# A change to a kernel

A Trainium2 kernel in raw Bass. Each change is traced through the code before it is run; then its result is given, and at the end why.

## The inputs

From the reference program:

~~~python
kernel_name = 'mk_seq_postln_d1_jaxref_r4_5f08f1'
~~~

The reference program's inputs, by name, type and shape:

~~~text
L0_attn_x: float32 [2, 2048, 256]
L0_attn_w_in: float32 [256, 1288]
L0_attn_conv_w: float32 [768, 4]
L0_attn_conv_b: float32 [768]
L0_attn_dt_bias: float32 [8]
L0_attn_a_log: float32 [8]
L0_attn_d_skip: float32 [8]
L0_attn_norm_w: float32 [512]
L0_attn_w_out: float32 [512, 256]
L0_attn_w_fc: float32 [256, 1024]
L0_attn_w_proj: float32 [1024, 256]
L0_ffn_w1_w: float32 [1024, 256]
L0_ffn_w1_s: float32 [1024]
L0_ffn_w2_w: float32 [1024, 256]
L0_ffn_w2_s: float32 [1024]
L0_ffn_h1_w: float32 [1024, 1024]
L0_ffn_h1_s: float32 [1024]
L0_ffn_h2_w: float32 [1024, 1024]
L0_ffn_h2_s: float32 [1024]
L0_ffn_w3_w: float32 [256, 1024]
L0_ffn_w3_s: float32 [256]
~~~

## The kernel

This version passes the check below. Parts that the changes do not touch are left out, as marked.

~~~python
from contextlib import ExitStack
import concourse.bass as bass
from concourse import mybir
F32 = mybir.dt.float32
F32R = mybir.dt.float32r
I32 = mybir.dt.int32
BF16 = mybir.dt.bfloat16
ALU = mybir.AluOpType
ACT = mybir.ActivationFunctionType
AX = mybir.AxisListType
P = 128
TILE = 512
CH = TILE // P
D = 256
KD = D // P
INNER = 512
KI = INNER // P
HEADS = 8
# ... lines 19 to 23 left out
PROJ = 2 * INNER + 2 * P + HEADS
HID = 4 * D
KH = HID // P
EPS_OUT = 1.1920929e-07
EPS_GATE = 1e-05
EPS_LN = 1e-05
LOW_BITS = 0xFFF
FAR = 1e30
CONV_ORDER = (4, 0, 1, 2, 3, 5)
TURN_XN = CH - 2
def pre_items(c):
# ... lines 35 to 43 stand in the diff
def dve_items(more):
    order = ["yoff0", "ydiag0"]
    order += ["yT0", "yoff1", "ydiag1"] + ["xnT0", "xnT1"] * more + ["wo0"]
    order += ["yT1", "yoff2", "ydiag2", "wo1"] + ["dtv"] * more
    order += ["yT2", "yoff3", "ydiag3", "wo2"]
    return order + ["yT3", "wo3", "hT0", "hT1"]
def hi_items(order):
# ... lines 51 to 57 stand in the diff
TAIL = orders([f"fc{j}" for j in range(3, KH)], [])
ACT_BANKS, DVE_BANKS = 2, 3
assert len(LOOP[0]) % ACT_BANKS == 0 and len(LOOP[1]) % DVE_BANKS == 0
# ... lines 61 to 68 left out
        self.orders = orders
        self.first = [sum(len(o[n]) for o in before) for n in range(3)]
        self.base = [f + len(o) * i for f, o in zip(self.first, orders)]
    def act(self, name):
        return self.base[0] + self.orders[0].index(name)
# ... lines 74 to 84 left out
def post_ln_block(nc, x, w_in, conv_w, conv_b, dt_bias, a_log, d_skip, norm_w, w_out, w_fc, w_proj,
                  w_ffn, s1, s2, sh1, sh2, s3, out, seq_len):
    N = x.shape[0]
    TILES = N // TILE
# ... lines 89 to 96 left out
    w_last = Where(LAST, 0, (HEAD, FIRST) + (LOOP,) * (TILES - 2))
    w_tail = Where(TAIL, 0, (HEAD, FIRST) + (LOOP,) * (TILES - 2) + (LAST,))
    ctx = ExitStack()
    with ctx:
        def sb(name, shape, dt=F32, into=ctx):
            return into.enter_context(nc.sbuf_tensor(name, shape, dt))
        def sem(name):
            return ctx.enter_context(nc.semaphore(name))
# ... lines 105 to 131 left out
        banks = [ctx.enter_context(nc.psum_tensor(f"bank{i}", [P, 512], F32)) for i in range(8)]
        raw = nc.dram_tensor("ffn_raw", (P, FFN_WORDS), F32, kind="Internal").ap()
        x1_dram = nc.dram_tensor("x1_rows", (N, D), F32, kind="Internal").ap()
        ident, ones = sb("ident", [P, P]), sb("ones", [P, P])
        eps = sb("eps", [P, 4])
        lowsum = sb("lowsum", [P, TILES * CHECKS])
        w_in_hi, w_in_lo = sb("w_in_hi", [P, KD, PROJ], F32R), sb("w_in_lo", [P, KD, PROJ], F32R)
# ... lines 139 to 143 left out
        s_masks = sem("masks_ready")
# ... lines 145 to 147 left out
        s_wlo = sem("weight_lo_ready")
# ... lines 149 to 156 left out
        a_ctx = ctx.enter_context(ExitStack())
        A = lambda name, shape, dt=F32: sb(name, shape, dt, a_ctx)
        tri_le = A("tri_le", [P, P])
        tri_gt = A("tri_gt", [P, P])
        tri_mid = A("tri_mid", [P, P])
        ident_b, never = A("ident_b", [P, P], BF16), A("never", [P, P], BF16)
        own_head, own_chunk = A("own_head", [P, HEADS]), A("own_chunk", [P, CH])
        keep = A("keep", [P, TILES], I32)
        w_out_hi, w_out_lo = A("w_out_hi", [P, KI, D], F32R), A("w_out_lo", [P, KI, D], F32R)
        w_fc_hi, w_fc_lo = A("w_fc_hi", [P, KD, HID], F32R), A("w_fc_lo", [P, KD, HID], F32R)
        w_pj_hi, w_pj_lo = A("w_pj_hi", [P, KH, D], F32R), A("w_pj_lo", [P, KH, D], F32R)
        conv_w_sb, conv_b_sb = A("conv_w_sb", [P, MC, TAPS]), A("conv_b_sb", [P, MC])
        dt_bias_b, neg_a, dskip_b = A("dt_bias_b", [P, HEADS]), A("neg_a", [P, HEADS]), A("dskip_b", [P, HEADS])
        norm_w_sb, a_log_b = A("norm_w_sb", [P, KI]), A("a_log_b", [P, HEADS])
        x_res = A("x_res", [P, CH, D])
        junk = A("junk", [P, INNER])
        xn = A("xn", [P, CH, D])
        xnT_hi, xnT_lo = A("xnT_hi", [P, KD, TILE], F32R), A("xnT_lo", [P, KD, TILE], F32R)
# ... lines 175 to 181 stand in the diff
        a = a4[:, 0, :]
        dec = A("dec", [P, 3, CH * HEADS])
        stat = A("stat", [P, 9, CH])
# ... lines 185 to 187 left out
        to_l, from_s = A("to_l", [P, HEADS, P], F32R), A("from_s", [P, CH, P], F32R)
        E = A("E", [P, 2, HEADS, P])
        GB = A("GB", [P, 2, 2 * P])
        xt, u, ud, y = (A(n, [P, 2, INNER]) for n in ("xt", "u", "ud", "y"))
        S = A("S", [P, 2, INNER])
# ... lines 193 to 197 left out
        MB = 3
# ... lines 199 to 204 left out
        st_bank = banks[5]
        pj_banks = banks[6:8]
        staged = [(xp[:].rearrange("p m n -> p (m n)")[:, 0:KD * PROJ], w_in_hi, w_in_lo, w_in),
# ... lines 208 to 212 left out
        s_xres = sem("x_kept")
        s_rsx = sem("x_rstd_ready")
        s_xn = sem("xn_ready")
        s_xh = sem("x_plus_h_ready")
        s_hst = sem("h_rms_step")
        s_EG = sem("decayed_scores_ready")
        s_ai = sem("act_item_ready")
        s_ad = sem("act_item_drained")
        s_di = sem("dve_item_ready")
        s_dd = sem("dve_item_drained")
# ... lines 223 to 228 stand in the diff
        s_start = sem("halo_and_state_cleared")
        s_own = sem("own_masks_ready")
        s_chi = sem("sum_hi_ready")
        s_clo = sem("sum_lo_ready")
# ... lines 233 to 244 left out
        s_cum = sem("sums_to_chunk_middle_ready")
# ... lines 246 to 255 left out
        s_sum = sem("low_bits_summed")
        s_as = sem("act_step")
# ... lines 258 to 264 stand in the diff
                def load_x(t, at):
                    ge(sp, s_xn, CH * t)
# ... lines 267 to 316 left out
                tile(i, i * ROWS, None, (i - 2) * ROWS, i * PIECE, i * PIECE + PART, None)
                store_x1(TILES - 2, (TILES - 2) * ROWS)
# ... lines 319 to 325 stand in the diff
                sp.wait_ge(s_x1o, 16 * (TILES - 1) + 1)
                sp.dma_start(x_in[:], rows(x1_dram, 0)).then_inc(s_x1i, 16)
                store_x1(TILES - 1, (TILES - 1) * TILE * D)
            @block.tensor
            def _(pe):
                def three(o, hi, lo, rhi, rlo, first, last):
                    pe.matmul(o, lo, rhi, start=first, stop=False, skip_group_check=True)
                    pe.matmul(o, hi, rlo, start=False, stop=False, skip_group_check=True)
                    return pe.matmul(o, hi, rhi, start=False, stop=last, skip_group_check=True)
                def act_item(w, name):
                    pe.wait_ge(s_ad, w.act(name) + 1)
                    return banks[w.act_bank(name)]
                def dve_item(w, name):
                    pe.wait_ge(s_dd, w.dve(name) + 1)
                    return banks[w.dve_bank(name)]
                def dve_drained(w, name):
                    pe.wait_ge(s_dd, w.dve(name) + 1 + DVE_BANKS)
                def turn_xn(w, t):
                    pe.wait_ge(s_xn, CH * t + CH)
                    for k in range(KD):
                        b = dve_item(w, f"xnT{k}")
                        for c in range(CH):
                            last = pe.transpose(b[:, c * P:(c + 1) * P], xn[:, c, k * P:(k + 1) * P], ident[:])
                        last.then_inc(s_di, 1)
                def xbc(w, m):
                    b = act_item(w, f"xbc{m}")
                    cols = slice(INNER + m * P, INNER + (m + 1) * P)
                    for k in range(KD):
                        last = three(b[:], w_in_hi[:, k, cols], w_in_lo[:, k, cols],
# ... lines 355 to 372 stand in the diff
                    tok = slice(c * P, (c + 1) * P)
# ... lines 374 to 385 stand in the diff
                    b = act_item(w, f"xt{c}")
                    pe.wait_ge(s_xc, MC * i + MC - 1)
                    for m in range(KI):
                        last = pe.transpose(b[:, m * P:(m + 1) * P], xc[:, m, tok], ident[:])
                    last.then_inc(s_ai, 1)
                def turn_b(w, i, c):
                    tok = slice(c * P, (c + 1) * P)
# ... lines 393 to 395 left out
                    pe.matmul(b[:, 0:P], xc[:, KI, tok], xc[:, KI + 1, tok], start=True, stop=True,
                              skip_group_check=True).then_inc(s_ai, 1)
                def exponents(w, i, c):
                    for n, name in enumerate(("dlo", "dhi")):
                        b = act_item(w, f"{name}{c}")
                        if c == 0 and n == 0:
                            pe.wait_ge(s_dop, 2 * i + 2)
                        src = to_l[:, n * 4:n * 4 + 4, :].rearrange("p h l -> p (h l)")
                        pe.matmul(b[:], from_s[:, c, :], src, start=True, stop=False)
# ... lines 405 to 415 stand in the diff
                    pe.wait_ge(s_sup, CH * i + c + 1)
                    pe.matmul(b[:], xc[:, KI + 1, tok], S[:, c % 2, :], start=True, stop=True).then_inc(s_di, 1)
                    b = dve_item(w, f"ydiag{c}")
                    pe.wait_ge(s_EG, CH * i + c + 1)
                    pe.wait_ge(s_u, 3 * (CH * i + c) + 2)
                    for n in range(HEADS):
# ... lines 422 to 427 stand in the diff
                    pe.wait_ge(s_y, CH * i + c + 1)
                    for k in range(KI):
                        last = pe.transpose(b[:, k * P:(k + 1) * P], y[:, c % 2, k * P:(k + 1) * P], ident[:])
                    last.then_inc(s_di, 1)
                def out_rows(w, i, c):
                    b = dve_item(w, f"wo{c}")
                    dve_drained(w, f"yT{c}")
                    for k in range(KI):
                        last = three(b[:, 0:D], yT_hi[:, k, :], yT_lo[:, k, :],
                                     w_out_hi[:, k, :], w_out_lo[:, k, :], k == 0, k == KI - 1)
                    last.then_inc(s_di, 1)
                def turn_h(w):
                    for k in range(KD):
                        b = dve_item(w, f"hT{k}")
                        dve_drained(w, f"wo{CH - 1}")
                        for c in range(CH):
                            last = pe.transpose(b[:, c * P:(c + 1) * P], h[:, c, k * P:(k + 1) * P], ident[:])
                        last.then_inc(s_di, 1)
                def fc(w, j, turned=None):
# ... lines 447 to 449 left out
                    cols = slice(j * P, (j + 1) * P)
                    for k in range(KD):
                        last = three(b[:], w_fc_hi[:, k, cols], w_fc_lo[:, k, cols],
                                     hT_hi[:, k, :], hT_lo[:, k, :], k == 0, k == KD - 1)
                    last.then_inc(s_ai, 1)
                def proj(i, j):
# ... lines 456 to 458 left out
                    for c in range(CH):
                        tok = slice(c * P, (c + 1) * P)
                        o = pj_banks[c // 2][:, (c % 2) * D:(c % 2 + 1) * D]
                        last = three(o, m_hi[:, j % MB, tok], m_lo[:, j % MB, tok], w_pj_hi[:, j, :],
                                     w_pj_lo[:, j, :], j == 0 and c % 2 == 0, j == KH - 1)
                    last.then_inc(s_pj, 1)
                def iteration(w, i, mlp, more):
                    turn_x(w, i, 0)
# ... lines 467 to 473 stand in the diff
                    main(w, i, 0)
                    if mlp:
# ... lines 476 to 495 left out
                    out_rows(w, i, 0)
# ... lines 497 to 504 stand in the diff
                        fc(w, 7)
                    turn_x(w, i, 3)
                    if mlp:
                        proj(i - 1, 6)
                    turn_b(w, i, 3)
                    if more:
                        xbc(w, 4)
                        xbc(w, 0)
# ... lines 513 to 519 stand in the diff
                    main(w, i, 3)
                    if more:
                        xbc(w, 1)
                        xbc(w, 2)
                    out_rows(w, i, 2)
                    if more:
                        xbc(w, 3)
                        xbc(w, 5)
                    turn_y(w, i, 3)
                    if more:
                        z_rows(w, 0)
# ... lines 531 to 537 stand in the diff
                        z_rows(w, 3)
                    fc(w, 0, w)
                    fc(w, 1)
                    fc(w, 2)
# ... lines 542 to 556 stand in the diff
                with pe.Fori(2, TILES - 1) as i:
                    iteration(w_loop(i), i, True, True)
                iteration(w_last, TILES - 1, True, False)
# ... lines 560 to 566 left out
            def _(act):
                LOG_EXP = "natural_log_exp_and_others"
                act.sem_inc(s_ad, ACT_BANKS)
                X_STEPS, DT_STEPS = CH + 1, 2
                C_STEPS, H_STEPS = 2 * CH, CH + 1
                def item(w, name):
                    act.wait_ge(s_ai, w.act(name) + 1)
                    return banks[w.act_bank(name)]
                def hi_part(w, name, dst):
                    act.wait_ge(s_di, w.dve(name) + 1)
                    nc.scalar.activation(dst, banks[w.dve_bank(name)][:], ACT.Copy).then_inc(s_hi, 1)
                def x_rms(step, t):
# ... lines 579 to 583 left out
                    nc.scalar.activation(rsx, lnx, ACT.Exp, scale=-0.5).then_inc(s_rsx, 1)
# ... lines 585 to 587 left out
                def xbc(w, t, m):
                    b = item(w, f"xbc{m}")
                    if m == CONV_ORDER[0]:
                        ge(act, s_halo, t)
# ... lines 592 to 600 stand in the diff
                    step.link(nc.scalar.activation(e_dt, ab_dt, ACT.Exp, scale=-1.0))
                    nc.scalar.activation(ln_dt, e_dt, ACT.Ln, bias=eps[:, 2:3]).then_inc(s_dtl, 1)
                def z_silu(w, t, c):
                    b = item(w, f"z{c}")
                    if c == 0:
                        ge(act, s_y, CH * t)
                    nc.scalar.activation(z_s[:, c, :], b[:], ACT.Silu).then_inc(s_ad, 1)
# ... lines 608 to 612 left out
                def rows(w, i, c):
# ... lines 614 to 616 left out
                    nc.scalar.activation(xt[:, c % 2, :], b[:], ACT.Copy).then_inc(s_ad, 1)
                def scores(w, i, c):
                    b = item(w, f"gb{c}")
                    if c >= 2:
                        act.wait_ge(s_si, CH * i + c - 1)
                        act.wait_ge(s_EG, CH * i + c - 1)
                    nc.scalar.activation(GB[:, c % 2, :], b[:, 0:2 * P], ACT.Copy).then_inc(s_ad, 1)
                def decays(w, i, c):
                    for half, name in enumerate(("dlo", "dhi")):
                        b = item(w, f"{name}{c}")
                        if c >= 2:
                            act.wait_ge(s_di, w.dve(f"ydiag{c - 2}") + 1)
                        dst = E[:, c % 2, half * 4:half * 4 + 4, :].rearrange("p h l -> p (h l)")
                        nc.scalar.activation(dst, b[:], ACT.Exp).then_inc(s_ad, 1)
                def sums_hi(t):
                    act.wait_ge(s_cum, t + 1)
                    ge(act, s_dop, 2 * t)
                    for dst, r in ((cum_l, slice(0, P // 2)), (cum_s, slice(P // 2, P))):
                        nc.scalar.activation(dst[r, :], st_bank[r, 0:P], ACT.Copy).then_inc(s_chi, 1)
                def gate_rms(step, w, i, c):
# ... lines 637 to 641 left out
                    nc.scalar.activation(rsy[:, c:c + 1], lny[:, c:c + 1], ACT.Exp, scale=-0.5).then_inc(s_rsy, 1)
# ... lines 643 to 661 left out
                def fc(w, t, j):
# ... lines 663 to 665 left out
                    nc.scalar.activation(m_fc[:, j % 2, :], b[:], ACT.Relu).then_inc(s_ad, 1)
                def fc_square(w, t, j):
                    m = m_fc[:, j % 2, :]
                    act.wait_ge(s_ad, w.act(f"fc{j}") + 1 + ACT_BANKS)
# ... lines 670 to 673 left out
                    nc.scalar.activation(m_hi[:, j % MB, :], m, ACT.Copy).then_inc(s_mh, 1)
                def iteration(w, i, before, more):
                    mlp = before is not None
# ... lines 677 to 679 left out
                    if mlp:
# ... lines 681 to 689 stand in the diff
                    if more:
                        x_rms(step, i + 1)
                    low_sum(i, 0)
                    if mlp:
# ... lines 694 to 713 left out
                    gate_rms(step, w, i, 0)
# ... lines 715 to 722 stand in the diff
                    rows(w, i, 3)
                    if mlp:
# ... lines 725 to 769 left out
                act.preload_act_table_set(LOG_EXP)
# ... lines 771 to 783 stand in the diff
                        softplus(step, w)
                    if j % 2:
# ... lines 786 to 789 left out
                        nc.scalar.activation(flat3(staged[n][1]), staged[n][0], ACT.Copy).then_inc(s_whi, 1)
# ... lines 791 to 795 left out
                act.wait_ge(s_wlo, len(staged))
# ... lines 797 to 808 left out
            def _(pool):
                pool.memset(ident[:], 0.0).then_inc(s_masks, 1)
                pool.memset(ones[:], 1.0).then_inc(s_masks, 1)
# ... lines 812 to 818 stand in the diff
                pool.affine_select(out=tri_le[:], in_=ones[:], compare_op=ALU.is_ge, fill=0.0, base=0,
                                   pattern=[[1, P]], channel_multiplier=-1).then_inc(s_masks, 1)
                pool.affine_select(out=tri_gt[:], in_=ones[:], compare_op=ALU.is_gt, fill=0.0, base=0,
                                   pattern=[[-1, P]], channel_multiplier=1).then_inc(s_masks, 1)
                pool.affine_select(out=half, in_=ones[:], compare_op=ALU.is_ge, fill=0.0, base=P // 2 - 1,
                                   pattern=[[0, P]], channel_multiplier=-1).then_inc(s_masks, 1)
                pool.memset(rsv[:], 0.0).then_inc(s_masks, 1)
                pool.wait_ge(s_masks, MASKS - 3)
                nc.gpsimd.tensor_copy(ident_b[:], ident[:]).then_inc(s_masks, 1)
                nc.gpsimd.tensor_scalar(never[:], tri_le[:], -1.0, FAR, ALU.add, ALU.mult).then_inc(s_masks, 1)
                nc.gpsimd.tensor_tensor(tri_mid[:], tri_le[:], half, ALU.subtract).then_inc(s_masks, 1)
                for n in range(1, len(staged)):
                    st, hi, lo, _ = staged[n]
                    pool.wait_ge(s_wlo, n)
                    pool.wait_ge(s_whi, n + 1)
                    nc.gpsimd.tensor_tensor(flat3(lo), st, flat3(hi).bitcast(F32), ALU.subtract).then_inc(s_wlo, 1)
                bc = lambda ap: ap.unsqueeze(2).broadcast_to([P, HEADS, HDIM])
                heads = lambda ap: ap.rearrange("p (h d) -> p h d", h=HEADS)
                def decay_operands(w, t):
                    pool.wait_ge(s_clo, 2 * t + 2)
                    if w is None:
                        pool.wait_ge(s_own, 4)
                        pool.wait_ge(s_wlo, len(staged))
                    else:
                        pool.wait_ge(s_ai, w.act(f"dhi{CH - 1}") + 1)
                    nc.gpsimd.tensor_tensor(
                        to_l[:], cum_l[:].bitcast(F32).unsqueeze(1).broadcast_to([P, HEADS, P]),
                        own_head[:].unsqueeze(2).broadcast_to([P, HEADS, P]), ALU.mult).then_inc(s_dop, 1)
                    nc.gpsimd.tensor_tensor(
                        from_s[:], cum_s[:].bitcast(F32).unsqueeze(1).broadcast_to([P, CH, P]),
                        own_chunk[:].unsqueeze(2).broadcast_to([P, CH, P]), ALU.mult).then_inc(s_dop, 1)
# ... lines 850 to 853 left out
                def m_lo_part(t, j):
                    pool.wait_ge(s_mh, KH * t + j + 1)
                    nc.gpsimd.tensor_tensor(m_lo[:, j % MB, :], m_fc[:, j % 2, :], m_hi[:, j % MB, :].bitcast(F32),
                                            ALU.subtract).then_inc(s_ml, 1)
                def rows(w, i, c):
                    b = c % 2
                    hs = slice(c * HEADS, (c + 1) * HEADS)
                    pool.wait_ge(s_ad, w.act(f"xt{c}") + 1 + ACT_BANKS)
                    if c >= 2:
                        pool.wait_ge(s_si, CH * i + c - 1)
                    nc.gpsimd.tensor_tensor(heads(u[:, b, :]), heads(xt[:, b, :]), bc(dt[:, hs]),
# ... lines 865 to 871 stand in the diff
                        pool.wait_ge(s_rsy, CH * i + c - 1)
                        pool.wait_ge(s_di, w.dve(f"yT{c - 2}") + 1)
                    nc.gpsimd.tensor_tensor(heads(y[:, b, :]), heads(xt[:, b, :]), bc(dskip_b[:]),
                                            ALU.mult).then_inc(s_u, 1)
# ... lines 876 to 881 stand in the diff
                    rows(w, i, 0)
                    if mlp:
                        m_lo_part(i - 1, 2)
                    decay_state(i, 0)
                    rows(w, i, 1)
                    if mlp:
                        m_lo_part(i - 1, 4)
                    decay_state(i, 1)
                    if norm:
                        x1_rstd(i - 2)
                    rows(w, i, 2)
                    if mlp:
                        m_lo_part(i - 1, 6)
                    decay_state(i, 2)
                    rows(w, i, 3)
                    decay_state(i, 3)
                    m_lo_part(i, 0)
                    if more:
                        decay_operands(w, i + 1)
# ... lines 901 to 911 left out
            def _(dve):
                dve.sem_inc(s_dd, DVE_BANKS)
# ... lines 914 to 916 left out
                per_chunk = lambda ap: ap.unsqueeze(1).broadcast_to([P, CH, HEADS])
                chunks = lambda ap: ap.rearrange("p (c h) -> p c h", c=CH)
                F_STEPS = MC * (TAPS - 2) + 4
                CM_STEPS = CH + 1
                def item(w, name):
                    dve.wait_ge(s_di, w.dve(name) + 1)
                    return banks[w.dve_bank(name)]
# ... lines 924 to 927 left out
                def norm_x(t):
                    dve.wait_ge(s_rsx, t + 1)
                    for c in range(CH):
                        nc.vector.tensor_scalar(xn[:, c, :], x_in[:, c, :], rsx[:, c:c + 1], None,
                                                ALU.mult).then_inc(s_xn, 1)
# ... lines 933 to 935 left out
                def taps(step, w, t, ms):
                    marks = {}
                    for tap in range(TAPS - 1):
                        for m in ms:
                            if tap == 0:
                                dve.wait_ge(s_ad, w.act(f"xbc{m}") + 1 + ACT_BANKS)
                            else:
                                step.wait(marks[m])
                            ins = nc.vector.scalar_tensor_tensor(out=xc[:, m, :], in0=xp[:, m, tap:tap + TILE],
                                                                 scalar=conv_w_sb[:, m, tap:tap + 1],
                                                                 in1=xc[:, m, :], op0=ALU.mult, op1=ALU.add)
                            if tap == TAPS - 2:
# ... lines 948 to 957 stand in the diff
                    step.link(nc.vector.tensor_tensor(r_dt, e_dt, c_dt, ALU.subtract))
                    step.link(nc.vector.tensor_tensor(l_dt, ln_dt, r_dt, ALU.add))
                    step.link(nc.vector.scalar_tensor_tensor(out=dt, in0=v_dt, scalar=0.0, in1=l_dt,
                                                             op0=ALU.max, op1=ALU.add))
                    nc.vector.tensor_tensor(a4[:].rearrange("p r (c h) -> p r c h", c=CH),
                                            chunks(dt).unsqueeze(1).broadcast_to([P, 4, CH, HEADS]),
                                            neg_a[:].unsqueeze(1).unsqueeze(1).broadcast_to([P, 4, CH, HEADS]),
                                            ALU.mult).then_inc(s_a, 1)
                def sums_lo(t):
                    dve.wait_ge(s_chi, 2 * t + 2)
                    for n, dst in enumerate((cum_l, cum_s)):
                        r = slice(n * 64 + 32, n * 64 + 64)
                        nc.vector.tensor_tensor(dst[r, :], st_bank[r, 0:P], dst[r, :].bitcast(F32),
                                                ALU.subtract).then_inc(s_clo, 1)
                def halo(t):
                    dve.wait_ge(s_cv, MC * t + MC)
                    k = keep[:, bass.ds(t, 1)].unsqueeze(2).broadcast_to([P, MC, HALO])
                    nc.vector.tensor_tensor(xp[:, :, 0:HALO].bitcast(I32), xp[:, :, TILE:].bitcast(I32), k,
                                            ALU.bitwise_and).then_inc(s_halo, 1)
                def scores(w, i, c):
                    dve.wait_ge(s_ad, w.act(f"dhi{c}") + 1 + ACT_BANKS)
                    e = E[:, c % 2, :, :]
                    nc.vector.tensor_tensor(e, e, GB[:, c % 2, 0:P].unsqueeze(1).broadcast_to([P, HEADS, P]),
                                            ALU.mult).then_inc(s_EG, 1)
                def main(step, w, i, c):
                    yc, hs = y[:, c % 2, :], slice(c * HEADS, (c + 1) * HEADS)
                    b = item(w, f"yoff{c}")
                    dve.wait_ge(s_u, 3 * (CH * i + c) + 3)
                    nc.vector.tensor_tensor(heads(tmp[:]), heads(b[:]),
                                            dec[:, 0, hs].unsqueeze(2).broadcast_to([P, HEADS, HDIM]),
                                            ALU.mult).then_inc(s_dd, 1)
                    b = item(w, f"ydiag{c}")
                    step.link(nc.vector.tensor_tensor(yc, yc, b[:], ALU.add))
                    nc.vector.tensor_tensor(tmp[:], tmp[:], yc, ALU.add).then_inc(s_dd, 1)
# ... lines 992 to 1049 left out
                def iteration(w, i, before, more, norm):
                    mlp = before is not None
# ... lines 1052 to 1077 left out
                    if mlp:
                        m_lo_part(i - 1, 7)
# ... lines 1080 to 1086 stand in the diff
                        taps(step, w, i + 1, (4, 0))
                    yT(w, 2)
# ... lines 1089 to 1114 left out
                dve.wait_ge(s_masks, MASKS)
                nc.vector.reduce_sum(own_head[:], ident[:].rearrange("p (j h) -> p h j", h=HEADS),
                                     AX.X).then_inc(s_own, 1)
                nc.vector.tensor_reduce(own_chunk[:], ident[:].rearrange("p (r c h) -> p c r h", c=CH, h=HEADS),
                                        AX.XY, ALU.add).then_inc(s_own, 1)
# ... lines 1120 to 1125 stand in the diff
                xnT(w)
                dve.wait_ge(s_stage[1], 16)
                dve.wait_ge(s_params, 96)
                for k in range(KI):
                    part = staged[1][0][:, k * D:(k + 1) * D]
                    nc.vector.tensor_scalar(part, part, norm_w_sb[:, k:k + 1], None, ALU.mult).then_inc(s_nw, 1)
                dve.wait_ge(s_wlo, 1)
                nc.vector.memset(xp[:, :, 0:HALO], 0.0).then_inc(s_start, 1)
# ... lines 1134 to 1140 stand in the diff
                dt_and_a(step, 0)
                taps(step, w, 0, (3, 5))
# ... lines 1143 to 1200 left out
        with nc.Block() as block:
# ... lines 1202 to 1226 left out
            def _(pe):
                def act_item(i, n):
                    pe.wait_ge(s_gd, NBA * i + n + 1)
                    return g_bank(n)
                def dve_item(i, n):
                    pe.wait_ge(s_td, NBD * i + KD + n + 1)
                    return t_bank(KD + n)
                def turn(t):
                    pe.wait_ge(s_x1i, 16 * t + 16)
                    for k in range(KD):
                        b = dve_item(t, k - KD)
                        for c in range(CH):
                            last = pe.transpose(b[:, c * P:(c + 1) * P], x1_in[:, c, k * P:(k + 1) * P], ident[:])
                        last.then_inc(s_ti, 1)
                def tile(i, exact, more, first):
                    def two(o, w, hi, lo, first, last, rows_out=False):
                        for n, v in enumerate((lo, hi)):
                            ww, vv = (w, v) if exact else (w.bitcast(F32), v.bitcast(F32))
                            a_, b_ = (vv, ww) if rows_out else (ww, vv)
                            ins = pe.matmul(o, a_, b_, start=first and n == 0, stop=last and n == 1,
                                            skip_group_check=True)
                        return ins
                    pe.wait_ge(s_td, NBD * i + KD + B_DVE_BANKS)
                    for j in range(KH):
                        cols = slice(j * P, (j + 1) * P)
                        for w, b, s in ((w1_sb, act_item(i, j), s_gi), (w2_sb, dve_item(i, j), s_ti)):
                            for k in range(KD):
                                last = two(b[:], w[:, k, cols], x1T_hi[:, k, :], x1T_lo[:, k, :], k == 0, k == KD - 1)
# ... lines 1255 to 1312 left out
                    def item(n):
                        act.wait_ge(s_gi, NBA * i + n + 1)
                        return g_bank(n)
# ... lines 1316 to 1453 left out
~~~

## The check

Each version is built for the chip and then run in the instruction-level simulator with its race detector on. The run must end, and the outputs must be finite and agree with the reference within bounds. A version can fail by a data race, a semaphore race, a deadlock, NaN or inf, wrong values, a read of memory that it has not written, or a refusal by the build. The simulator fills memory that was never written with NaN and refuses most reads of bytes that still belong to an earlier tile.

## Change 1, to the kernel above

~~~diff
--- before.py
+++ after.py
@@ -35,9 +35,9 @@
     return [f"{n}{c}" for n in ("xt", "gb", "dlo", "dhi")]
 def act_items(mlp, more):
     fcs = lambda *js: [f"fc{j}" for j in js]
-    order = ["xt0", "gb0", "cums", "dlo0", "dhi0"]
+    order = ["xt0", "gb0", "dlo0", "dhi0"]
     order += fcs(3) * mlp + pre_items(1) + fcs(4) * mlp
-    order += fcs(5) * mlp + pre_items(2) + fcs(6) * mlp + ["dt"] * more
+    order += fcs(5) * mlp + pre_items(2) + fcs(6) * mlp
     order += fcs(7) * mlp + ["xt3", "gb3"] + ["xbc4", "xbc0"] * more + ["dlo3", "dhi3"]
     order += ["xbc1", "xbc2", "xbc3", "xbc5", "z0", "z1", "z2", "z3"] * more
     return order + fcs(0, 1, 2)
@@ -51,7 +51,7 @@
     return [n for n in order if "T" in n]
 def orders(act, dve):
     return act, dve, hi_items(dve)
-HEAD = orders(["dt"] + [f"xbc{m}" for m in CONV_ORDER] + [f"z{c}" for c in range(CH)], ["xnT0", "xnT1", "dtv"])
+HEAD = orders([f"xbc{m}" for m in CONV_ORDER] + [f"z{c}" for c in range(CH)], ["xnT0", "xnT1", "dtv"])
 FIRST = orders(act_items(False, True), dve_items(True))
 LOOP = orders(act_items(True, True), dve_items(True))
 LAST = orders(act_items(True, False), dve_items(False))
@@ -175,7 +175,7 @@
         xp = A("xp", [P, MC, HALO + TILE])
         xc = A("xc", [P, MC, TILE])
         z_s = A("z_s", [P, CH, INNER])
-        dtT = A("dtT", [P, TILE])
+        w_dt = A("w_dt", [P, KD, 2 * HEADS], F32R)
         sm = A("sm", [P, 8, CH * HEADS])
         v_dt, ab_dt, e_dt, ln_dt, c_dt, r_dt, l_dt, dt = (sm[:, i, :] for i in range(8))
         a4 = A("a4", [P, 4, CH * HEADS])
@@ -223,6 +223,10 @@
         s_hi = sem("activation_hi_ready")
         s_dtl = sem("dt_log_ready")
         s_a = sem("a_ready")
+        s_dec = sem("chunk_decays_ready")
+        s_tot = sem("chunk_totals_ready")
+        s_vdt = sem("dt_bias_step")
+        s_wdt = sem("dt_weights_ready")
         s_cv = sem("conv_ready")
         s_xc = sem("xc_ready")
         s_halo = sem("halo_kept")
@@ -258,7 +262,7 @@
         s_ds = sem("dve_step")
         def m_split(eng, t, j):
             eng.wait_ge((s_ml, s_mld)[j % 2], KH // 2 * t + j // 2 + 1)
-        MASKS = 16
+        MASKS = 15
         with nc.Block() as block:
             @block.sync
             def _(sp):
@@ -319,7 +323,7 @@
                 for n, v in enumerate((s1, s2, sh1, sh2)):
                     sp.dma_start(scale[:, n, :], v).then_inc(s_par, 16)
                 sp.wait_ge(s_raw, 16 * TILES)
-                sp.wait_ge(s_ai, w_last.act("cums") + 1)
+                sp.wait_ge(s_ai, w_last.act("xt0") + 1)
                 load_ffn(sp, "w1", w1_sb, s_w[0])
                 load_ffn(sp, "w2", w2_sb, s_w[1])
                 sp.wait_ge(s_xn, CH * TILES)
@@ -355,18 +359,15 @@
                                      xnT_hi[:, k, :], xnT_lo[:, k, :], k == 0, k == KD - 1)
                     last.then_inc(s_ai, 1)
                 def dt_rows(w):
-                    b = act_item(w, "dt")
+                    b = dve_item(w, "dtv")
                     dve_drained(w, "xnT1")
-                    cols = slice(PROJ - HEADS, PROJ)
-                    for k in range(KD):
-                        last = three(b[0:HEADS, :], w_in_hi[:, k, cols], w_in_lo[:, k, cols],
-                                     xnT_hi[:, k, :], xnT_lo[:, k, :], k == 0, k == KD - 1)
-                    last.then_inc(s_ai, 1)
-                def turn_dt(w):
-                    b = dve_item(w, "dtv")
-                    pe.wait_ge(s_ad, w.act("dt") + 1 + ACT_BANKS)
                     for c in range(CH):
-                        last = pe.transpose(b[:, c * P:(c + 1) * P], dtT[:, c * P:(c + 1) * P], ident[:])
+                        tok, o = slice(c * P, (c + 1) * P), b[:, c * 2 * HEADS:(c + 1) * 2 * HEADS]
+                        for k in range(KD):
+                            pe.matmul(o, xnT_hi[:, k, tok], w_dt[:, k, :], start=c == 0 and k == 0, stop=False,
+                                      skip_group_check=True)
+                            last = pe.matmul(o[:, 0:HEADS], xnT_lo[:, k, tok], w_dt[:, k, 0:HEADS], start=False,
+                                             stop=c == CH - 1 and k == KD - 1, skip_group_check=True)
                     last.then_inc(s_di, 1)
                 def z_rows(w, c):
                     b = act_item(w, f"z{c}")
@@ -374,12 +375,6 @@
                     for k in range(KD):
                         last = three(b[:], xnT_hi[:, k, tok], xnT_lo[:, k, tok],
                                      w_in_hi[:, k, 0:INNER], w_in_lo[:, k, 0:INNER], k == 0, k == KD - 1)
-                    last.then_inc(s_ai, 1)
-                def sums_of_a(w, i):
-                    b = act_item(w, "cums")
-                    pe.wait_ge(s_a, i + 1)
-                    for n, tri in enumerate((tri_le, tri_gt, ones)):
-                        last = pe.matmul(b[:, n * CH * HEADS:(n + 1) * CH * HEADS], tri[:], a, start=True, stop=True)
                     last.then_inc(s_ai, 1)
                 def turn_x(w, i, c):
                     tok = slice(c * P, (c + 1) * P)
@@ -405,11 +400,14 @@
                         pe.matmul(b[:].rearrange("p (h l) -> p h l", l=P), ident_b[:],
                                   never[:].unsqueeze(1).broadcast_to([P, 4, P]), start=False,
                                   stop=True).then_inc(s_ai, 1)
-                def sums_to_middle(t):
+                def sums(t):
                     pe.wait_ge(s_a, t + 1)
                     pe.wait_ge(s_sup, CH * t + 1)
-                    pe.matmul(st_bank[:, 0:P], a4[:].rearrange("p r n -> p (r n)"), tri_mid[:], start=True,
-                              stop=True).then_inc(s_cum, 1)
+                    pe.matmul(st_bank[:, 0:P], a4[:].rearrange("p r n -> p (r n)"), tri_mid[:], start=True, stop=True)
+                    for n, tri in enumerate((tri_le, tri_gt)):
+                        last = pe.matmul(st_bank[:, P + n * CH * HEADS:P + (n + 1) * CH * HEADS], tri[:], a, start=True,
+                                         stop=True)
+                    last.then_inc(s_cum, 1)
                 def main(w, i, c):
                     tok = slice(c * P, (c + 1) * P)
                     b = dve_item(w, f"yoff{c}")
@@ -422,6 +420,8 @@
                         hs = slice(n * HDIM, (n + 1) * HDIM)
                         last = pe.matmul(b[:, hs], E[:, c % 2, n, :], u[:, c % 2, hs], start=True, stop=True)
                     last.then_inc(s_di, 1)
+                    if c == 0:
+                        pe.wait_ge(s_dec, i + 1)
                     pe.matmul(st_bank[:], GB[:, c % 2, P:2 * P], ud[:, c % 2, :], start=True, stop=True).then_inc(s_si, 1)
                 def turn_y(w, i, c):
                     b = dve_item(w, f"yT{c}")
@@ -467,7 +467,6 @@
                     if mlp:
                         proj(i - 1, 0)
                     turn_b(w, i, 0)
-                    sums_of_a(w, i)
                     exponents(w, i, 0)
                     if mlp:
                         proj(i - 1, 1)
@@ -497,8 +496,6 @@
                     if mlp:
                         fc(w, 6)
                         proj(i - 1, 5)
-                    if more:
-                        dt_rows(w)
                     turn_y(w, i, 1)
                     main(w, i, 2)
                     if mlp:
@@ -513,7 +510,7 @@
                     exponents(w, i, 3)
                     out_rows(w, i, 1)
                     if more:
-                        turn_dt(w)
+                        dt_rows(w)
                     if mlp:
                         proj(i - 1, 7)
                     turn_y(w, i, 2)
@@ -531,7 +528,7 @@
                         z_rows(w, 1)
                     out_rows(w, i, 3)
                     if more:
-                        sums_to_middle(i + 1)
+                        sums(i + 1)
                         z_rows(w, 2)
                     turn_h(w)
                     if more:
@@ -542,15 +539,14 @@
                 pe.wait_ge(s_masks, MASKS)
                 w = w_head
                 turn_xn(w, 0)
+                pe.wait_ge(s_wdt, 2)
+                dt_rows(w)
                 pe.wait_ge(s_wlo, 1)
-                dt_rows(w)
                 for m in CONV_ORDER:
                     xbc(w, m)
-                    if m == CONV_ORDER[0]:
-                        turn_dt(w)
                 for c in range(CH):
                     z_rows(w, c)
-                sums_to_middle(0)
+                sums(0)
                 pe.wait_ge(s_wlo, len(staged))
                 iteration(w_first, 0, False, True)
                 iteration(w_loop(1), 1, True, True)
@@ -592,9 +588,6 @@
                     nc.scalar.activation(xp[:, m, HALO:], b[:], ACT.Copy)
                     nc.scalar.activation(xc[:, m, :], b[:], ACT.Copy,
                                          scale=conv_w_sb[:, m, TAPS - 1:TAPS]).then_inc(s_ad, 1)
-                def dt_copy(w):
-                    b = item(w, "dt")
-                    nc.scalar.activation(dtT[0:HEADS, :], b[0:HEADS, :], ACT.Copy).then_inc(s_ad, 1)
                 def softplus(step, w):
                     act.wait_ge(s_dd, w.dve("dtv") + 1 + DVE_BANKS)
                     step.link(nc.scalar.activation(ab_dt, v_dt, ACT.Abs))
@@ -681,9 +674,9 @@
                         fc_square(before, i - 1, 2)
                     scores(w, i, 0)
                     act.preload_act_table_set(LOG_EXP)
-                    b = item(w, "cums")
-                    nc.scalar.activation(dec[:].rearrange("p n c -> p (n c)"), b[:, 0:3 * CH * HEADS],
-                                         ACT.Exp).then_inc(s_ad, 1)
+                    act.wait_ge(s_clo, 2 * i + 2)
+                    nc.scalar.activation(dec[:, 0:2, :].rearrange("p n c -> p (n c)"),
+                                         st_bank[:, P:P + 2 * CH * HEADS], ACT.Exp).then_inc(s_dec, 1)
                     decays(w, i, 0)
                     if mlp:
                         h_rms(i - 1, before)
@@ -715,8 +708,6 @@
                     if mlp:
                         fc(w, i - 1, 6)
                         fc_square(w, i - 1, 6)
-                    if more:
-                        dt_copy(w)
                     yT(w, 1)
                     if mlp:
                         fc(w, i - 1, 7)
@@ -771,13 +762,13 @@
                 act.wait_ge(s_masks, MASKS)
                 x_rms(step, 0)
                 act.wait_ge(s_stage[0], 16)
+                staged_dt = staged[0][0].rearrange("p (k n) -> p k n", k=KD)[:, :, PROJ - HEADS:]
+                nc.scalar.activation(w_dt[:, :, 0:HEADS], staged_dt, ACT.Copy).then_inc(s_wdt, 1)
                 nc.scalar.activation(flat3(w_in_hi), staged[0][0], ACT.Copy).then_inc(s_whi, 1)
                 w = w_head
                 xnT(w)
                 act.wait_ge(s_params, 96)
                 nc.scalar.activation(neg_a[:], a_log_b[:], ACT.Exp).then_inc(s_nega, 1)
-                act.wait_ge(s_wlo, 1)
-                dt_copy(w)
                 for j, m in enumerate(CONV_ORDER):
                     xbc(w, 0, m)
                     if j == 3:
@@ -812,7 +803,6 @@
                 for n, v in enumerate((EPS_OUT, EPS_GATE, 1.0, -0.5)):
                     pool.memset(eps[:, n:n + 1], v).then_inc(s_masks, 1)
                 pool.memset(S[:, 0, :], 0.0).then_inc(s_masks, 1)
-                pool.memset(dtT[:], 0.0).then_inc(s_masks, 1)
                 pool.wait_ge(s_masks, 2)
                 pool.affine_select(out=ident[:], in_=ident[:], compare_op=ALU.not_equal, fill=1.0, base=0,
                                    pattern=[[-1, P]], channel_multiplier=1).then_inc(s_masks, 1)
@@ -865,7 +855,8 @@
                                             ALU.mult).then_inc(s_u, 1)
                     pool.wait_ge(s_u, 3 * (CH * i + c) + 1)
                     if c == 0:
-                        pool.wait_ge(s_ad, w.act("cums") + 1 + ACT_BANKS)
+                        pool.wait_ge(s_dec, i + 1)
+                        nc.gpsimd.tensor_tensor(dec[:, 2, :], dec[:, 0, :], dec[:, 1, :], ALU.mult).then_inc(s_tot, 1)
                     nc.gpsimd.tensor_tensor(heads(ud[:, b, :]), heads(u[:, b, :]), bc(dec[:, 1, hs]),
                                             ALU.mult).then_inc(s_u, 1)
                     if c >= 2:
@@ -876,6 +867,8 @@
                 def decay_state(i, c):
                     b, o = c % 2, 1 - c % 2
                     pool.wait_ge(s_sup, CH * i + c + 1)
+                    if c == 0:
+                        pool.wait_ge(s_tot, i + 1)
                     nc.gpsimd.tensor_tensor(heads(S[:, o, :]), heads(S[:, b, :]),
                                             bc(dec[:, 2, c * HEADS:(c + 1) * HEADS]), ALU.mult).then_inc(s_sdec, 1)
                 def iteration(w, i, mlp, more, norm):
@@ -948,10 +941,12 @@
                                 ins.then_inc(s_cv, 1)
                             else:
                                 marks[m] = step.mark(ins)
-                def bias_dt(w):
-                    b = item(w, "dtv")
-                    nc.vector.tensor_tensor(chunks(v_dt), b[:].rearrange("p (c n) -> p c n", c=CH)[:, :, 0:HEADS],
-                                            per_chunk(dt_bias_b[:]), ALU.add).then_inc(s_dd, 1)
+                def bias_dt(w, t):
+                    b = item(w, "dtv")[:, 0:CH * 2 * HEADS].rearrange("p (c n) -> p c n", c=CH)
+                    nc.vector.tensor_tensor(chunks(v_dt), b[:, :, HEADS:], per_chunk(dt_bias_b[:]),
+                                            ALU.add).then_inc(s_vdt, 1)
+                    dve.wait_ge(s_vdt, t + 1)
+                    nc.vector.tensor_tensor(chunks(v_dt), b[:, :, 0:HEADS], chunks(v_dt), ALU.add).then_inc(s_dd, 1)
                 def dt_and_a(step, t):
                     dve.wait_ge(s_dtl, t + 1)
                     step.link(nc.vector.tensor_scalar(c_dt, e_dt, 1.0, -1.0, ALU.add, ALU.add))
@@ -1080,7 +1075,7 @@
                     scores(w, i, 3)
                     add_out(w, i, 1)
                     if more:
-                        bias_dt(w)
+                        bias_dt(w, i + 1)
                     low_bits(i, 2)
                     low_bits(i, 3)
                     if more:
@@ -1120,6 +1115,10 @@
                 nc.vector.memset(cum_l[P // 2:P, :].bitcast(F32), -1.0).then_inc(s_own, 1)
                 nc.vector.memset(cum_s[0:P // 2, :].bitcast(F32), 1.0).then_inc(s_own, 1)
                 w = w_head
+                dve.wait_ge(s_wdt, 1)
+                staged_dt = staged[0][0].rearrange("p (k n) -> p k n", k=KD)[:, :, PROJ - HEADS:]
+                nc.vector.tensor_tensor(w_dt[:, :, HEADS:], staged_dt, w_dt[:, :, 0:HEADS].bitcast(F32),
+                                        ALU.subtract).then_inc(s_wdt, 1)
                 dve.wait_ge(s_whi, 1)
                 nc.vector.tensor_tensor(flat3(w_in_lo), staged[0][0], flat3(w_in_hi).bitcast(F32),
                                         ALU.subtract).then_inc(s_wlo, 1)
@@ -1134,7 +1133,7 @@
                 dve.wait_ge(s_nega, 1)
                 nc.vector.tensor_scalar(neg_a[:], neg_a[:], -1.0, None, ALU.mult).then_inc(s_nega, 1)
                 dve.wait_ge(s_start, 2 + TILES // SEQ_TILES)
-                bias_dt(w)
+                bias_dt(w, 0)
                 taps(step, w, 0, (4, 0))
                 taps(step, w, 0, (1, 2))
                 dve.wait_ge(s_nega, 2)
~~~

### Trace

1. The hunks in order.
   - `act_items` and `HEAD` lose "cums" and "dt".
   - `dtT` is replaced by `w_dt` [128,2,16] F32R.
   - New semaphores are `s_dec`, `s_tot`, `s_vdt` and `s_wdt`. MASKS goes from 16 to 15.
   - The sync engine waits on "xt0" instead of "cums".
   - PE `dt_rows` writes token-major into the "dtv" bank. `turn_dt` and `sums_of_a` go.
   - `sums` also writes `st_bank` columns 128..191. `main` waits `s_dec` at c == 0, and the calls move.
   - ACT loses `dt_copy`. `dec` rows 0 and 1 come from `st_bank`, and the high part of `w_dt` is written in the prologue.
   - Pool drops a memset, forms `dec[:, 2, :]`, and waits `s_dec` and `s_tot`.
   - DVE `bias_dt` has two ops, and the prologue writes the low part of `w_dt`.

2. Item counts. LOOP act items were 5+6+7+7+8+3 = 36 and are now 34, still even, so `assert len(LOOP[0]) % ACT_BANKS == 0` holds. HEAD goes from 11 to 10 and FIRST from 31 to 29. ACT drops one `s_ad` increment for each of the two removed items, and PE drops the matching `s_ai` increments. `w.act(name)` recomputes from the lists. DVE lists are unchanged: "dtv" follows "wo1", and PE calls `dt_rows` right after `out_rows(w, i, 1)`. Counts agree.

3. MASKS. The Pool increments are ident, ones (2), eps (6), S (7), ident select (8), tri_le (9), tri_gt (10), half (11), rsv (12), then three more (15). The middle wait is MASKS-3 = 12, exactly the number before it. No wait is short or unreachable.

4. Who writes `w_dt` before the first read? ACT waits `s_stage[0]`, copies columns 1280..1287 of each k into 0:8, and makes `s_wdt` 1. DVE waits 1, writes 8:16 and makes it 2. PE has `pe.wait_ge(s_wdt, 2)`. The first wait can be met only by ACT, since DVE's increment comes after it. The staged view is 2*1288 = 2576 words, so the slice is in bounds. Both writers store F32R.

5. The staged bytes lie in `xp`. Can ACT's `xbc` overwrite them while DVE still reads, now that ACT's `wait_ge(s_wlo, 1)` is gone? PE issues `xbc` only after `s_wdt` 2 and `s_wlo` 1, and ACT's `item` waits `s_ai` from that `xbc`. DVE's own halo memset waits `s_wlo` 1, later in its strict FIFO. Both readers are covered through PE.

6. `dt_rows` in PSUM. Chunk c takes columns 16c..16c+15, 64 in all. `start` is true only at c=0, k=0. That clears the bank's bits, and all outputs cover 128 partitions. At c=1, k=0 the bits of columns 16..31 are clear, so the 16-wide product overwrites; the 8-wide xnT_lo product finds 16..23 set and adds. At k=1 both add. This is the accumulation rule of the Trainium skill's PSUM page. Columns 0:8 hold hi*hi + lo*hi and 8:16 hold hi*lo, the three products of the old `three`. `stop` is set only on the final matmul; the skill says that flag has no effect on hardware, and these calls carry `skip_group_check=True`.

7. Inputs and bank of `dt_rows`. `dve_drained(w, "xnT1")` in HEAD waits `s_dd` >= 1+1+3 = 5, so both halves of xnT exist. `dve_item` waits 2+1 = 3 for the bank. In the loop the call still precedes `z_rows`, so xnT is not yet replaced. A cycle in the head? ACT reaches `xnT` after two copies, DVE after two subtractions, and neither waits on dt. None.

8. `bias_dt`. The first op adds PSUM columns 8:16 and the bias, raising `s_vdt` to t+1. DVE waits t+1, then adds columns 0:8 and raises `s_dd` once. Calls use t=0, then i+1 = 1, 2, ..., one per tile. Each op has one PSUM tensor input. ACT's softplus waits the same `s_dd` value and thus sees the full sum.

9. `st_bank` order for tile t. PE waits `s_a` t+1 and `s_sup` 4t+1, writes 0:128, 128:160, 160:192, and raises `s_cum` on the last, MATMULs completing in order. ACT reads 0:128 for `s_chi` 2t+2; DVE then reads for `s_clo` 2t+2; ACT then reads 128:192. Does PE's next write to bank 5 collide with that ACT read? PE's `main` at c=0 waits `s_dec` i+1, which that read raises. For i=0 the values are `s_clo` 2 and `s_dec` 1; for i=5 they are 12 and 6. The three starts clear only bits, each column range being complete in a single matmul, so data stays. No two engines overlap here.

10. Overwriting `dec`. Could ACT at tile i overwrite values still read for tile i-1? Pool's last `dec[:, 1]` read feeds `ud`, which PE consumes for `s_si`. Pool's last `dec[:, 2]` read produces the decayed S behind `s_sdec`. The DVE state-update lines are left out; `S` shows that the update needs both. PE's `sums` waits `s_sup` 4i+1, after that update, and `s_clo` lies behind it. DVE's `dec[:, 0]` read precedes its `sums_lo` in the FIFO. The write is behind all of them.

11. Total decay. `tri_le` gives the sum over p<=j and `tri_gt` over p>j, so exp times exp is the exp of the whole chunk sum. Pool waits `s_dec` before the product. `decay_state(i, 0)` waits `s_tot` i+1, and chunks 1..3 follow that wait on Pool. DVE's `dec[:, 0]` read waits `s_u` +3, issued by Pool after `s_dec`. `s_u` still gains three per chunk.

12. Deadlock from ACT's new `s_clo` wait? The next ACT item dlo0 already needed `s_dop` 2i+2, which Pool raises only after `s_clo` 2i+2. The wait therefore asks for nothing later than before. `s_dec` precedes Pool's ud and PE's main, and ACT needs neither before it.

13. The `a4` overwrite for t+1: PE's only reads are in `sums(t)`, behind `s_cum`, and DVE passes `sums_lo(t)` first. `tri_mid`, `tri_le` and `tri_gt` are covered by MASKS = 15.

14. Sync engine. "xt0" of LAST completes after all `z_rows` and `xbc` of the previous iteration, the last readers of `w_in_*`; dt now reads `w_dt`. The definition of `w1_sb` is left out, so which bytes it overlays is not visible. If it is the `w_in` tensors, xt0 is late enough.

15. Space falls: 2048 bytes leave and 128 arrive. Four more semaphores are few against the 256 on the core, of which some are reserved.

16. The riskiest new access is ACT's late read of `st_bank` columns 128:192, closed by `act.wait_ge(s_clo, 2 * i + 2)` before it and `pe.wait_ge(s_dec, i + 1)` after it. No fault was found. What remains open is the unseen overlay of `w1_sb` and the builder's view of the unstopped dt columns. The forecast is a pass.

Verdict before the run: it passes the check (chance of passing: 86 in 100).

### Result

The version passed the check. It also gave the right result on a Trainium2 chip.

## Why change 1 passed

A near version failed with a data race:

~~~text
PsumBankConflict: PSUM bank conflict (core 0): Activation READ(bank5) and the earlier PE WRITE(bank5) both use PSUM bank 5, partitions 0-31, and nothing orders them: the earlier instruction is PE instruction #87 and engine Activation is only synchronized with PE instructions through #85.
Prior Instruction I-286 :  PE Matmult out=[dt.float32@bank5_set+160:[[512, 128], [1, 32]]] in=[dt.float32@a4_set:[[128, 128], [1, 32]], dt.float32@tri_gt_set:[[128, 128], [1, 128]]] start_tensor_calc=True stop_tensor_calc=True tile_size=(128, 128) tile_position=(0, 0)  update:S[sums_to_chunk_middle_ready]++1
[cut]
~~~

From that version to this one (the hunks that bear on the fault; 9 others are left out):

~~~diff
--- before.py
+++ after.py
@@ -397,10 +397,12 @@
                             pe.wait_ge(s_dop, 2 * i + 2)
                         src = to_l[:, n * 4:n * 4 + 4, :].rearrange("p h l -> p (h l)")
-                        pe.matmul(b[:], from_s[:, c, :], src, start=True, stop=True).then_inc(s_ai, 1)
+                        pe.matmul(b[:], from_s[:, c, :], src, start=True, stop=False)
+                        pe.matmul(b[:].rearrange("p (h l) -> p h l", l=P), ident_b[:],
+                                  never[:].unsqueeze(1).broadcast_to([P, 4, P]), start=False,
+                                  stop=True).then_inc(s_ai, 1)
                 def sums(t):
                     pe.wait_ge(s_a, t + 1)
                     pe.wait_ge(s_sup, CH * t + 1)
-                    pe.matmul(st_bank[:, 0:P], a4[:].rearrange("p r n -> p (r n)"), tri_mid[:], start=True,
-                              stop=True).then_inc(s_cum, 1)
+                    pe.matmul(st_bank[:, 0:P], a4[:].rearrange("p r n -> p (r n)"), tri_mid[:], start=True, stop=True)
                     for n, tri in enumerate((tri_le, tri_gt)):
                         last = pe.matmul(st_bank[:, P + n * CH * HEADS:P + (n + 1) * CH * HEADS], tri[:], a, start=True,
@@ -621,5 +623,5 @@
                         nc.scalar.activation(dst, b[:], ACT.Exp).then_inc(s_ad, 1)
                 def sums_hi(t):
-                    act.wait_ge(s_cum, 2 * t + 1)
+                    act.wait_ge(s_cum, t + 1)
                     ge(act, s_dop, 2 * t)
                     for dst, r in ((cum_l, slice(0, P // 2)), (cum_s, slice(P // 2, P))):
@@ -673,5 +675,5 @@
                     scores(w, i, 0)
                     act.preload_act_table_set(LOG_EXP)
-                    act.wait_ge(s_cum, 2 * i + 2)
+                    act.wait_ge(s_clo, 2 * i + 2)
                     nc.scalar.activation(dec[:, 0:2, :].rearrange("p n c -> p (n c)"),
                                          st_bank[:, P:P + 2 * CH * HEADS], ACT.Exp).then_inc(s_dec, 1)
~~~

The easiest place to break is bank 5. `sums` now writes it three times: columns 0:128, 128:160 and 160:192. ACT's `sums_hi` reads columns 0:128 of the same bank.

The version is safe because only the third matmul carries `last.then_inc(s_cum, 1)`, and `sums_hi` waits `act.wait_ge(s_cum, t + 1)`. The Trainium skill's TensorE page says MATMULs complete in program order, so that increment covers all three.

The near version also incremented `s_cum` on the first matmul, and `sums_hi` waited `2 * t + 1`, which is 1 at t = 0. The first matmul alone meets that. Its message fits: the write is #87 at `bank5_set+160`, and ACT is synchronized only through #85, the first matmul of the three. The ACT read's id is cut, and both ACT reads of bank 5 touch partitions 0-31. The later one waited `2 * i + 2`, which is 2 at i = 0 and is met only by #87, so the read synchronized only through #85 is the one in `sums_hi`.

The columns are disjoint, but the message and the skill's PSUM page both count a conflict by bank and 32-partition quadrant.

The later ACT read is kept off DVE's `sums_lo` reads by `act.wait_ge(s_clo, 2 * i + 2)`. `pe.wait_ge(s_dec, i + 1)` keeps PE's next write behind it. The near version's `s_cum` wait there named no DVE read; a fault from that alone is not run.

The trace in hindsight. The forecast was right. Step 9 decided it: it puts `s_cum` on the last matmul, and then orders both ACT reads, the DVE reads and PE's next write. It never quotes `act.wait_ge(s_cum, t + 1)`, and step 16 ranks the later ACT read as riskiest, while the near run failed at the earlier one. Steps 7, 10 and 13 lean on left-out lines: the `xnT` bodies, the DVE state update and the calls that place `sums_lo`. Step 14 leaves the overlay of `w1_sb` open. The passing run settles for the checker both doubts of step 16, the overlay and the dt columns without `stop`; the right result on the chip supports the same.

To carry over. When matmuls are added to a PSUM bank that another engine reads in the same 32-partition quadrant, check that each of these writes is covered by the reader's wait or kept behind the read, even if the read takes only the first write's columns, and that reads by two other engines there are ordered too.
